# A change to a kernel

A Trainium2 kernel in raw Bass. Each change is traced through the code before it is run; then its result is given, and at the end why.

## The inputs

From the reference program:

~~~python
kernel_name = 'mk_vit_tower_d2_tok_img1024_r4_e839d7'
~~~

The reference program's inputs, by name, type and shape:

~~~text
x: float32 [16, 3, 96, 96]
L0_tok_ln1_w: float32 [768]
L0_tok_ln1_b: float32 [768]
L0_tok_lin_w: float32 [768, 256]
L0_tok_lin_b: float32 [256]
L0_tok_ln2_w: float32 [256]
L0_tok_ln2_b: float32 [256]
L0_tok_pos_embedding: float32 [1, 37, 256]
L0_tok_cls_token: float32 [1, 1, 256]
L0_attn_Wq: float32 [256, 256]
L0_attn_bq: float32 [256]
L0_attn_Wkv: float32 [32, 256]
L0_attn_bkv: float32 [32]
L0_attn_Wo: float32 [256, 256]
L0_attn_bo: float32 [256]
L0_ffn_gate_w: float32 [256, 8]
L0_ffn_gate_bias: float32 [8]
L0_ffn_w_gate: float32 [8, 256, 128]
L0_ffn_w_up: float32 [8, 256, 128]
L0_ffn_w_down: float32 [8, 128, 256]
L0_ffn_sw_gate: float32 [256, 256]
L0_ffn_sw_up: float32 [256, 256]
L0_ffn_sw_down: float32 [256, 256]
L1_attn_Wq: float32 [256, 256]
L1_attn_bq: float32 [256]
L1_attn_Wk: float32 [256, 256]
L1_attn_Wv: float32 [256, 256]
L1_attn_bv: float32 [256]
L1_attn_Wo: float32 [256, 256]
L1_attn_bo: float32 [256]
L1_attn_lna_w: float32 [256]
L1_attn_lnc_w: float32 [16]
L1_attn_lnd_w: float32 [16]
L1_attn_Wlq: float32 [16, 16]
L1_attn_blq: float32 [16]
L1_attn_Wlk: float32 [16, 16]
L1_attn_blk: float32 [16]
L1_attn_Wlv: float32 [16, 16]
L1_attn_blv: float32 [16]
L1_attn_temp: float32 []
L1_attn_threshold: float32 []
L1_attn_factor: float32 []
L1_ffn_w_gate: float32 [768, 256]
L1_ffn_w_up: float32 [768, 256]
L1_ffn_w_down: float32 [256, 768]
~~~

## The kernel

This version passes the check below. Parts that the changes do not touch are left out, as marked.

~~~python
from contextlib import ExitStack
import concourse.bass as bass
from concourse import mybir
F32 = mybir.dt.float32
ALU = mybir.AluOpType
ACT = mybir.ActivationFunctionType
AX = mybir.AxisListType
P = 128
B = 16
NG = 6
T = NG * NG + 1
PS = 16
# ... lines 13 to 15 left out
HD = 16
NH = 8
NT = B * T
TT = 5
# ... lines 20 to 35 left out
NB = D // BLK
EPS = 1e-5
SM = HD ** -0.5
MAGIC = 1.5 * 2.0 ** 23
QA = 32767.0
QWT = 7.0
TINY = 1e-12
HP = NT // 2
TF = 2 * NH
# ... lines 45 to 51 stand in the diff
def fills():
    f = []
    for t in range(TT):
        f.append((("ad", t), "act"))
    for g in range(2):
        for k in range(6):
            f.append((("xp", k, g), "act" if k % 2 else "dve"))
    for i in range(3):
        f.append((("y", i), "dve"))
    for n in ("q0", "o0", "v1", "o1"):
        f.append((("wT", n), "act"))
    f.append((("wkvT",), "act"))
    f.append((("wl",), "dve"))
    f.append((("wn",), "dve"))
    f.append((("bl",), "dve"))
    f.append((("bq",), "act"))
    for i in range(3):
        f.append((("xT", 0, i), "act"))
    f.append((("k0",), "dve"))
    for g in range(6):
        f.append((("q0", g), "act" if g % 2 else "dve"))
    f.append((("v0",), "dve"))
    for u in range(2):
        f.extend((("S", u, j), "dve") for j in range(4))
    f.extend((("pw", n), "act") for n in range(2))
    f.extend((("wc", n), "act") for n in ("q", 1, 2, 3))
    f.append((("cst",), "act"))
    for u in range(2):
        f.extend((("PT", u, t), "act" if u == 0 or t % 2 == 0 else "dve") for t in range(RT))
        if u:
            f.append((("wo", 0, 0), "dve"))
        f.extend((("PV", u, g), "act") for g in range(2))
    f.extend((("wo", 0, j), "dve") for j in range(1, 3))
    for i in range(3):
        f.append((("xT", 1, i), "act"))
    f.extend((("lg", c), "act") for c in range(2))
    f.append((("lgT",), "act"))
    for e in range(NX + 1):
        if e < NX:
            for c in range(2):
                f.append((("g", e, c), "act"))
                f.append((("u", e, c), "dve"))
        if 1 <= e <= NE or e == NX:
            for i in range(3):
                f.append((("d", min(e - 1, NE), i), "dve"))
    f.extend((("fw", n), "dve" if n % 2 else "act") for n in range(9))
# ... lines 98 to 117 stand in the diff
        if a == 1:
            f.append((("nc", "k", 3, 0), "act"))
        if a == 3:
            f.append((("df",), "dve"))
        f.extend((("O", a, u), "dve") for u in us)
        if a == 1:
            f.append((("nc", "k", 3, 1), "act"))
        f.extend((("OT", a, u), "dve") for u in us)
        if a < 3:
            f.extend((("nc", "q", a + 1, u), "dve") for u in us)
        if a == 1:
            f.extend((("nv", 3, u), "act") for u in us)
    f.extend((("out", 3, u), "dve") for u in us)
    for i in range(3):
        f.append((("wo", 1, i), "dve"))
    f.extend(max_fills(0))
    for i in range(3):
        f.append((("xT", 3, i), "act"))
    for w in ("ga", "up"):
        for o in range(FC):
            for c in range(2):
                f.append(((w, o, c), "act"))
                if (w, o) == ("up", 0):
                    f.append((("mxT" if c == 0 else "mxB", 1), "dve"))
    f.extend(max_fills(2))
    f.extend(max_fills(3))
    f.extend(max_fills(4))
    for t in range(TT):
        f.append((("dn", t), "dve"))
# ... lines 147 to 160 left out
def build(nc, i, out):
    with ExitStack() as ctx:
        def sb(name, *shape):
            return ctx.enter_context(nc.sbuf_tensor(name, list(shape), F32))
        def sem(name):
            return ctx.enter_context(nc.semaphore(name))
# ... lines 167 to 207 left out
        fvalsT = cut(small, KD * B * P).rearrange("p (u m n) -> p u m n", u=2, m=B)
# ... lines 209 to 214 left out
        composed = {"q": wT["q1"], 1: wT["k1"], 2: k_two, 3: k_three}
# ... lines 216 to 228 left out
        turned_heads = cur[:, 0:2 * CF].rearrange("p (u t) -> p u t", u=2)
        xc = cur[:, 2 * CF:4 * CF].rearrange("p (k u t) -> p k u t", k=KD, u=2)
        v_tok = cur[:, 4 * CF:6 * CF].rearrange("p (u n) -> p u n", u=2)
        hid = cur[:, 0:3 * NT].rearrange("p (n t) -> p n t", n=3)
        passes = sb("passes", P, NG * D)
        pass_out = [passes[:, n * KD * CF:(n + 1) * KD * CF].rearrange("p (k t) -> p k t", k=KD) for n in range(2)]
        q_base = passes[:, 4 * CF:6 * CF].rearrange("p (u t) -> p u t", u=2)
        squares_n = qT[:, 0:2 * (2 * CF + TF)].rearrange("p (u t) -> p u t", u=2)
# ... lines 237 to 239 left out
        cen_all = sb("cen", P, NR * CF)
        cen = cen_all[:, :].rearrange("p (n t) -> p n t", n=NR)
        silu = cen_all[:, 0:2 * HP].rearrange("p (c t) -> p c t", c=2)
        sqr_all = sb("sqr", P, NR * CF)
        sqr = sqr_all[:, :].rearrange("p (n t) -> p n t", n=NR)
        r_lin, r_ln2w, r_ln2b = (sqr_all[:, n * D:(n + 1) * D] for n in range(3))
        rsd_all = sb("rsd", P, NR * CF)
# ... lines 247 to 254 left out
        fprobs, fheads = (probs_all[:, n * 2 * CF:(n + 1) * 2 * CF].rearrange(
            "p (u t) -> p u t", u=2) for n in range(2))
        queries_n = sb("queries_n", P, 2, 2 * CF + TF)
        fprobsT = sb("fprobsT", P, 2, 2 * CF + TF)
# ... lines 259 to 265 left out
        head_of = sb("head_of", P, NH)
# ... lines 267 to 272 left out
        nhalf = sb("nhalf", P, 8)
# ... lines 274 to 290 left out
        q_w = sb("q_w", P, 3)
        k_w = sb("k_w", P, 3, NH)
        temps = sb("temps", P, 4, 3)
        r_bo = [sb("r_bo0", P, D), sb("r_bo1", P, D)]
        r_gb = sb("r_gb", P, NE)
        gate_w = sb("gate_w", P, KD, NE)
        st = sb("st", P, 18, 6)
        mv = sb("mv", P, NG, 2)
        var = sb("var", P, 8)
# ... lines 300 to 307 stand in the diff
        route = sb("route", P, TT, NE)
        bs = sb("bs", P, 3, FC * NB)
        bi = sb("bi", P, 3, FC * NB)
        mx = sb("mx", P, 8)
        gmx = sb("gmx", 1, 8)
        part = sb("part", P, 2 * FC)
        qs = sb("qs", P, 6, 2)
        dfs = sb("dfs", P, 8)
        banks = [ctx.enter_context(nc.psum_tensor(f"bank{n}", [P, 512], F32)) for n in range(8)]
# ... lines 317 to 325 left out
        rstd_ready = sem("rstd_ready")
# ... lines 327 to 334 left out
        xn_ready = sem("xn_ready")
        exp_done = sem("exp_done")
        root_done = sem("root_done")
        keys_rooted = sem("keys_rooted")
        keys_normed_dve = sem("keys_normed_dve")
        keys_normed_pool = sem("keys_normed_pool")
        keys_squared = sem("keys_squared")
        fkeys_spread = sem("fkeys_spread")
        fkeys_spread_dve = sem("fkeys_spread_dve")
# ... lines 344 to 349 stand in the diff
        fexp_done = sem("fexp_done")
        image_rows_ready = sem("image_rows_ready")
        fw_ready = sem("fw_ready")
        mx_ready = sem("mx_ready")
        wl8_ready = sem("wl8_ready")
        gate_ready = sem("gate_ready")
        temps_ready = sem("temps_ready")
        temps_rooted = sem("temps_rooted")
        sig_done = sem("sig_done")
# ... lines 359 to 370 left out
        def emptied(eng, key):
            who, nth = NTH[key]
            eng.wait_ge(emptied_by[who], nth)
        def bank_of(key):
            return banks[FILL[key] % 8]
        def take(eng, key):
            filled(eng, key)
            return bank_of(key)
# ... lines 379 to 384 left out
        def _(sp):
# ... lines 386 to 401 left out
            for col, v in ((c_bk0, kv[0:HD]), (c_lnc, i["L1_attn_lnc_w"]), (c_lnd, i["L1_attn_lnd_w"])):
                sp.dma_start(col, v.unsqueeze(0).to_broadcast([NH, HD]).unsqueeze(2)).then_inc(cols_in, 16)
# ... lines 404 to 429 left out
        def _(pool):
            links = [0]
            def link(ins):
                links[0] += 1
                ins.then_inc(pool_chain, 1)
                pool.wait_ge(pool_chain, links[0])
            pool.memset(ident[:, :], 0.0)
            pool.memset(head_of[:, :], 1.0)
# ... lines 438 to 440 left out
            pool.memset(eps_c[:, :], EPS)
            pool.memset(nhalf[:, :], -0.5)
# ... lines 443 to 449 left out
            pool.affine_select(out=head_of[:, :], in_=head_of[:, :], compare_op=ALU.is_ge, fill=0.0, base=0,
# ... lines 451 to 453 left out
            link(pool.affine_select(out=head_of[:, :], in_=head_of[:, :], compare_op=ALU.is_ge, fill=0.0, base=HD - 1,
# ... lines 455 to 457 left out
            pool.tensor_copy(token_of, ident[0:T, 0:T].unsqueeze(1).to_broadcast([T, B, T]))
# ... lines 459 to 463 left out
            def inverse_root(rows, cols):
                roots[0] += 1
                pool.wait_ge(var_ready, roots[0])
                pool.tensor_tensor(rstd[0:rows, cols], var[0:rows, cols], nhalf[0:rows, cols], ALU.pow).then_inc(rstd_ready, 1)
# ... lines 468 to 470 left out
            pool.wait_ge(rstd_ready, 1)
            w = NG - 1
            for c in range(NC):
                ins = pool.tensor_scalar(po[:, w, c, :, :], pv[:, c, :, w, :], mv[0:96, w, 0:1], rstd[0:96, w:w + 1],
# ... lines 475 to 480 left out
            pool.tensor_tensor(temps[:, 0, :], temps[:, 3, :], nhalf[:, 0:3], ALU.pow).then_inc(temps_rooted, 1)
# ... lines 482 to 487 left out
            for h_ in range(2):
                ins = pool.tensor_tensor(vals[0:G3, :, :, h_, h_ * HD:(h_ + 1) * HD],
                                         vb[:, :, :].unsqueeze(2).to_broadcast([G3, 6, 3, HD]),
                                         slot_of[:, :].unsqueeze(1).unsqueeze(3).to_broadcast([G3, 6, 3, HD]), ALU.mult)
            ins.then_inc(vals_ready, 1)
            for u in range(2):
                for j in range(4):
                    pool.wait_ge(sums_ready, 4 * u + j + 1)
                    v = probs[:, u, :, 2 * j:2 * j + 2, :]
                    pool.tensor_tensor(v, v, row_sum[:, u, j].unsqueeze(3).to_broadcast([P, RT, 2, T]),
                                       ALU.mult).then_inc(probs_ready, 1)
            inverse_root(P, slice(0, TT))
            filled(pool, ("wo", 0, 2))
# ... lines 501 to 511 stand in the diff
                emptied(pool, ("xT", 2, j))
            for k in range(KD):
                ins = pool.tensor_copy(xc[:, k].rearrange("p u (b t) -> p (u b) t", t=TF),
                                       xT[:, k, 0:NT].rearrange("p (b t) -> p b t", t=T)[:, :, 0:TF])
            ins.then_inc(x_compact, 1)
            def spread(a, u, heads_):
                keys = keys_n[:, u, 0:CF].rearrange("p (m k) -> p m k", m=B)
                for n in heads_:
                    ins = pool.tensor_scalar(fkeys[a - 1][:, u, :, n, :], keys, k_w[:, a - 1, n:n + 1], 1.0, ALU.mult, ALU.mult)
                ins.then_inc(fkeys_spread, 1)
# ... lines 522 to 527 stand in the diff
                    pool.wait_ge(fkeys_spread, KEYS[a - 1, u] + 1)
                    pool.wait_ge(fkeys_spread_dve, KEYS[a - 1, u] + 1)
                    pool.tensor_tensor(keys_n[:, u, 0:CF], cen[:, KEYS[a, u] - 2, :], rsd[:, KEYS[a, u] % NR, :],
                                       ALU.mult).then_inc(keys_normed_pool, 1)
                for u in range(2):
                    pool.wait_ge(keys_normed_pool, KEYS[a, u] - 1)
                    spread(a, u, range(POOL_HEADS[a - 1]))
            roots[0] += 1
            inverse_root(P, slice(0, TT))
            n = FC * NT // 3
# ... lines 538 to 545 left out
        def _(act):
            links = [0]
            def link(ins):
                links[0] += 1
                ins.then_inc(act_chain, 1)
                act.wait_ge(act_chain, links[0])
            def empty(ins):
                ins.then_inc(emptied_by["act"], 1)
# ... lines 554 to 560 left out
            for n, name in enumerate(("lq", "lk", "lv")):
                act.dma_start(wl[:, n, :], i["L1_attn_W" + name]).then_inc(attn_w_in, 16)
                act.dma_start(blr[:, n:n + 1], i["L1_attn_b" + name].unsqueeze(1), allow_slow_non_contiguous=True).then_inc(attn_w_in, 16)
            act.dma_start(gate_w[:, :, :], i["L0_ffn_gate_w"].rearrange("(k p) e -> p k e", p=P)).then_inc(attn_w_in, 16)
            for t in range(TT):
                n = P if t < TT - 1 else LAST
                b = take(act, ("ad", t))
                empty(act.copy(addend[0:n, t, :], b[0:n, 0:D + 1]))
            act.wait_ge(cols_in, 16 * N_COLS)
            for g in range(2):
                for k in range(1, 6, 2):
                    b = take(act, ("xp", k, g))
                    empty(act.activation(patch_columns(k, g), patches_turned(b),
                                         ACT.Identity, scale=c_ln1w[:, k:k + 1], bias=c_ln1b[:, k:k + 1]))
            for n in ("q0", "o0", "v1", "o1"):
                b = take(act, ("wT", n))
                empty(act.copy(wT[n].rearrange("p k o -> p (k o)"), b[:, :]))
            b = take(act, ("wkvT",))
            empty(act.copy(wkvT.rearrange("p k n d -> p (k n d)"), b[:, 0:4 * HD]))
            b = take(act, ("bq",))
            empty(act.copy(bqh[:, :], b[:, 0:2 * NH]))
            def turned(n, scales=None, js=range(3)):
                for j in js:
                    b = take(act, ("xT", n, j))
                    tiles = 2 if j < 2 else 1
                    for k in range(KD):
                        dst = xT[:, k, 2 * j * P:(2 * j + tiles) * P].rearrange("p (t c) -> p t c", c=P)
                        src = b[:, 0:tiles * D].rearrange("p (t k c) -> p t k c", k=KD, c=P)[:, :, k, :]
                        if scales is None:
                            ins = act.copy(dst, src)
# ... lines 591 to 608 left out
            def probs_turned(u, t):
                b = take(act, ("PT", u, t))
                n = min(P, R - t * P)
                empty(act.copy(probsT[u][:, :, t * P:t * P + n], b[0:G3, 0:3 * P].rearrange("p (g r) -> p g r", g=3)[:, :, 0:n]))
            def heads_out(u, g):
                b = take(act, ("PV", u, g))
                m = CB * u + 4 * g
                empty(act.copy(attT[:, :, m * T:(m + 4) * T].rearrange("p i (b t) -> p b i t", t=T),
                               b[:, 0:8 * T].rearrange("p (b i t) -> p b i t", b=4, i=2)))
            def powers(n):
                b = take(act, ("pw", n))
                empty(act.copy(wlT[:, 5 + 3 * n:8 + 3 * n, :].rearrange("p m n -> p (m n)"), b[:, 0:3 * P]))
            def composed_weights(n):
                b = take(act, ("wc", n))
                empty(act.mul(composed[n].rearrange("p k o -> p (k o)"), b[:, :], KSCALE))
            def constants():
                b = take(act, ("cst",))
                act.activation(cst[:, 0:6], b[:, 0:6], ACT.Identity, bias=bl[:, 2:3])
                act.copy(cst[:, 6:10], b[:, 6:10])
                act.activation(cst[:, 11:13], b[:, 11:13], ACT.Identity, bias=bl[:, 1:2])
                act.copy(cst[:, 10:11], bl[:, 1:2])
# ... lines 630 to 651 left out
            def weight_turned(n):
                w, j = n // 3, n % 3
                b = take(act, ("fw", n))
                if w < 2:
                    empty(act.copy(fT[w][:, :, j * D:(j + 1) * D], b[:, :].rearrange("p (k o) -> p k o", k=KD)))
                else:
                    empty(act.copy(fT[2][:, 2 * j:2 * j + 2, :], b[:, :].rearrange("p (c o) -> p c o", c=2)))
            turned(1)
            for c in range(2):
                b = take(act, ("lg", c))
                empty(act.copy(logits[:, c * NP // 2:(c + 1) * NP // 2], b[0:NE, 0:NP // 2]))
# ... lines 663 to 677 left out
            def keys_squared_(a, u):
                b = take(act, ("nc", "k", a, u))
                bias = c_keys[:, a - 1:a]
                if a > 1:
                    act.activation(cen[:, KEYS[a, u] - 2, :], b[:, 0:CF], ACT.Identity, bias=bias)
                if a == 3:
                    act.wait_ge(keys_rooted, KEYS[1, u] + 1)
                empty(act.activation(sqr[:, KEYS[a, u] % NR, :], b[:, 0:CF], ACT.Square, bias=bias))
            def keys_root(a, u):
                b = take(act, ("nv", a, u))
                v = rsd[:, KEYS[a, u] % NR, :]
                if a == 3:
                    act.wait_ge(keys_normed_dve, u + 1)
                empty(act.activation(v, b[:, 0:CF], ACT.Ln, bias=eps_c[:, 0:1]))
                emptied(act, ("nv", a, u))
                act.activation(v, v, ACT.Exp, scale=-0.5).then_inc(keys_rooted, 1)
# ... lines 694 to 700 left out
            def queries_root(a):
# ... lines 702 to 707 left out
                act.activation(v, v, ACT.Exp, scale=-0.5).then_inc(q_rooted, 1)
# ... lines 709 to 711 left out
            def fprobs_turned(a, u):
# ... lines 713 to 715 left out
                for f in range(KD):
                    ins = act.copy(fprobsT[:, u, TF + f * CF:TF + (f + 1) * CF].rearrange("p (b c) -> p b c", b=CB)[:, :, 0:TF],
                                   b[:, 0:CF].rearrange("p (b f t) -> p b f t", b=CB, f=KD)[:, :, f, :])
# ... lines 719 to 726 left out
                for f in range(KD):
                    ins = act.activation(pass_out[a - 1][:, u, f * P:(f + 1) * P], b[:, f * P:(f + 1) * P], ACT.Identity,
                                         bias=c_heads[:, a - 1, f:f + 1])
                empty(ins)
            for u in us:
                keys_squared_(1, u)
            for u in us:
                keys_root(1, u)
            act.wait_ge(squares_cleared, 1)
# ... lines 736 to 744 stand in the diff
                    for u in us:
# ... lines 746 to 751 stand in the diff
                    keys_squared_(3, 0)
                if a < 3:
                    for u in us:
                        next_base(a, u)
                if a == 1:
                    keys_squared_(3, 1)
                if a < 3:
                    for u in us:
                        queries_squared(a + 1, u)
                if a == 1:
                    for u in us:
                        keys_root(3, u)
            turned(3)
            for w, dst in (("ga", gate), ("up", up)):
                for o in range(FC):
                    for c in range(2):
                        b = take(act, (w, o, c))
                        empty(act.copy(dst[:, o * NT + c * HP:o * NT + (c + 1) * HP], b[:, 0:HP]))
                    if w == "up" and o % 2:
                        n = slice((o // 2) * FC * NT // 3, (o // 2 + 1) * FC * NT // 3)
                        act.wait_ge(gate_ready, o // 2 + 1)
                        link(act.activation(sig[:, n], gate[:, n], ACT.Sigmoid, scale=qs[:, 1, 0:1]))
                        act.activation(sig[:, n], sig[:, n], ACT.Identity, scale=65536.0,
                                       bias=magic_c[:, 0:1]).then_inc(sig_done, 1)
            act.wait_ge(up_scaled, 1)
            for n in range(3):
                v = up[:, n * FC * NT // 3:(n + 1) * FC * NT // 3]
                link(act.activation(v, v, ACT.Identity, scale=qs[:, 2, 1:2], bias=magic_c[:, 0:1]))
# ... lines 780 to 782 left out
            link(act.activation(v, v, ACT.Identity, scale=qs[:, 3, 1:2], bias=magic_c[:, 0:1]))
            act.activation(v, v, ACT.Identity, bias=magic_c[:, 1:2]).then_inc(silu_on_grid, 1)
        @block.vector
        def _(dve):
            links = [0]
            def link(ins):
                links[0] += 1
                ins.then_inc(dve_chain, 1)
                dve.wait_ge(dve_chain, links[0])
            def empty(ins):
                ins.then_inc(emptied_by["dve"], 1)
# ... lines 794 to 796 left out
            def variance_given(ins, between=None):
                roots[0] += 1
                ins.then_inc(var_ready, 1)
                if between:
                    between()
                dve.wait_ge(rstd_ready, roots[0])
# ... lines 803 to 812 left out
                dve.tensor_copy(first[:, 0:1], ident[0:T, 0:1]).then_inc(table_ready, 1)
            def statistics(ts):
                for t in ts:
                    ins = dve.bn_stats(st[:, t, :], h[:, t, :])
                return ins
            def layer_norm(n, stats, between=None):
                link(stats)
                for t in range(TT):
                    ins = dve.bn_aggr(mv[:, t, :], st[:, t, :])
# ... lines 822 to 828 stand in the diff
            def tiles_of(j):
                return range(2 * j, min(2 * j + 2, TT))
            pv = img[0:96, :].rearrange("p (c line n q) -> p c line n q", c=NC, line=PS, n=NG)
            for c in range(NC):
                dve.wait_ge(images_in[c], 16)
                for w in range(NG):
                    ins = dve.bn_stats(st[0:96, 3 * w + c, :], pv[:, c, :, w, :])
            link(ins)
            for w in range(NG):
                ins = dve.bn_aggr(mv[0:96, w, :], st[0:96, 3 * w:3 * w + 3, :].rearrange("p a b -> p (a b)"))
            link(ins)
            variance_given(dve.tensor_scalar(var[0:96, 0:NG], mv[0:96, :, 1], EPS, None, ALU.add), make_table)
            po = patches[0:96, :].rearrange("p (n c line q) -> p n c line q", n=NG, c=NC, line=PS)
            for w in range(NG - 1):
                for c in range(NC):
                    ins = dve.tensor_scalar(po[:, w, c, :, :], pv[:, c, :, w, :], mv[0:96, w, 0:1], rstd[0:96, w:w + 1],
# ... lines 845 to 848 left out
            dve.tensor_scalar(mean_m[:, :, :], head_of[:, :].unsqueeze(2).to_broadcast([P, NH, HD]), 1.0 / HD, None, ALU.mult)
            id16 = ident[0:HD, 0:HD].unsqueeze(1).to_broadcast([HD, NH, HD])
# ... lines 851 to 866 left out
            dve.tensor_copy(bq8[:, :, :], bq16[:, :].unsqueeze(1).to_broadcast([2 * NH, NH, HD]))
            dve.tensor_copy(wl8[:, :, :, :], wl[:, :, :].unsqueeze(2).to_broadcast([HD, 3, NH, HD])).then_inc(wl8_ready, 1)
            for j in range(3):
# ... lines 870 to 873 left out
                empty(dve.tensor_tensor(v, b[0:n, 0:len(ts) * D].rearrange("p (t n) -> p t n", t=len(ts)),
                                        r_lin[0:n, :].unsqueeze(1).to_broadcast([n, len(ts), D]), ALU.add))
# ... lines 876 to 879 left out
                for t in ts:
                    ins = dve.bn_aggr(mv[0:n, t, :], st[0:n, t, :])
                link(ins)
                variance_given(dve.tensor_scalar(var[0:n, cs], mv[0:n, cs, 1], EPS, None, ALU.add))
                emptied(dve, ("ad", ts[-1]))
                link(dve.tensor_tensor(masked[0:n, cs], rstd[0:n, cs], addend[0:n, cs, D], ALU.mult))
                for t in ts:
                    ins = dve.tensor_scalar(h[0:n, t, :], h[0:n, t, :], mv[0:n, t, 0:1], masked[0:n, t:t + 1],
                                            ALU.subtract, ALU.mult)
                link(ins)
                link(dve.tensor_tensor(v, v, r_ln2w[0:n, :].unsqueeze(1).to_broadcast([n, len(ts), D]), ALU.mult))
# ... lines 891 to 894 left out
            empty(dve.tensor_tensor(wlT[:, 0:4, :].rearrange("p m (h d) -> p m h d", h=NH),
                                    b[:, :].rearrange("p (m h d) -> p m h d", m=4, h=NH),
                                    head_of[:, :].unsqueeze(1).unsqueeze(3).to_broadcast([P, 4, NH, HD]), ALU.mult))
            b = take(dve, ("wn",))
            empty(dve.tensor_tensor(wlT[:, 4, :].rearrange("p (h d) -> p h d", h=NH), b[:, 0:P].rearrange("p (h d) -> p h d", h=NH),
                                    head_of[:, :].unsqueeze(2).to_broadcast([P, NH, HD]), ALU.mult))
# ... lines 901 to 908 left out
            for a in range(3):
                dve.tensor_scalar(k_w[:, a, :], head_of[:, :], q_w[:, a:a + 1], None, ALU.mult)
            dve.tensor_scalar(c_hbq1, c_bq1, KSCALE, None, ALU.mult).then_inc(scales_in_use, 1)
            link(dve.tensor_reduce(image_rows16[:, :, :], ident.rearrange("p (j s k) -> p s k j", j=4, s=2), AX.X, ALU.add))
            dve.tensor_copy(image_rows[:, :, :, :],
                            image_rows16[:, :, :].unsqueeze(2).to_broadcast([P, 2, NH, TF])).then_inc(image_rows_ready, 1)
            def add_projection(n):
                dve.wait_ge(xn_ready, TT * (1 if n == 0 else 3))
                dve.tensor_tensor(h[:, 0:TT - 1, :], h[:, 0:TT - 1, :],
                                  r_bo[n][:, :].unsqueeze(1).to_broadcast([P, TT - 1, D]), ALU.add)
# ... lines 919 to 930 left out
            def scores(u, j):
                b = take(dve, ("S", u, j))[:, 0:RT * 2 * T].rearrange("p (t s k) -> p t s k", t=RT, s=2)
                link(dve.tensor_reduce(row_max[:, u, j], b, AX.X, ALU.max))
                empty(dve.tensor_tensor(probs[:, u, :, 2 * j:2 * j + 2, :], b,
                                        row_max[:, u, j].unsqueeze(3).to_broadcast([P, RT, 2, T]), ALU.subtract))
# ... lines 936 to 948 left out
            for g in range(0, 6, 2):
                b = take(dve, ("q0", g))
                ns = slice(3 * g, 3 * g + 3)
                empty(dve.tensor_tensor(qT_bth[:, ns], b[:, 0:12 * T].rearrange("p (n b t) -> p n b t", n=3, b=4),
                                        bqh[:, ns].unsqueeze(2).unsqueeze(3).to_broadcast([P, 3, 4, T]), ALU.add))
            b = take(dve, ("v0",))[:, 0:6 * HD].rearrange("p (u g d) -> p u g d", u=2, g=3)
            bv = bv_row[:, :].unsqueeze(1).unsqueeze(1)
            v = vb.rearrange("p (u g) d -> p u g d", u=2)
            link(dve.memset(vb[64:G3, :, :], 0.0))
            link(dve.tensor_tensor(v[:, :, 0:2, :], b[0:G3, :, 0:2, :], bv[0:G3].to_broadcast([G3, 2, 2, HD]), ALU.add))
            ins = dve.tensor_tensor(v[0:2 * T, :, 2, :], b[0:2 * T, :, 2, :],
                                    bv_row[0:2 * T, :].unsqueeze(1).to_broadcast([2 * T, 2, HD]), ALU.add)
# ... lines 961 to 976 left out
            def dequantise(w, step):
                v = fraw[w].rearrange("p (n k) -> p n k", k=BLK)
                s_ = bs[:, w, :].unsqueeze(2).to_broadcast([P, FC * NB, BLK])
                i_ = bi[:, w, :].unsqueeze(2).to_broadcast([P, FC * NB, BLK])
# ... lines 981 to 1000 left out
            def top2(values, rank, n):
                other = values.unsqueeze(2).to_broadcast([P, TT, n, n])
                own = values.unsqueeze(3).to_broadcast([P, TT, n, n])
# ... lines 1004 to 1006 left out
                link(dve.tensor_tensor(gb, gb, low[:, 0:n, 0:n].unsqueeze(1).to_broadcast([P, TT, n, n]), ALU.mult))
# ... lines 1008 to 1010 left out
            link(dve.tensor_tensor(sfc, sc[:, :, :], r_gb[:, :].unsqueeze(1).to_broadcast([P, TT, NE]), ALU.add))
# ... lines 1012 to 1014 left out
            link(dve.tensor_tensor(tmp.rearrange("p t (g j) -> p t g j", j=2), pair,
                                   grk.unsqueeze(3).to_broadcast([P, TT, 4, 2]), ALU.mult))
# ... lines 1017 to 1021 left out
            link(dve.tensor_tensor(route[:, :, :], route[:, :, :], den.unsqueeze(2).to_broadcast([P, TT, NE]), ALU.mult))
# ... lines 1023 to 1078 left out
            def queries(a, u):
                b = take(dve, ("nc", "q", a, u))
                if a == 1:
                    dst = queries_n[:, u, TF:].rearrange("p (f b t) -> p f b t", f=KD, t=2 * TF)[:, :, :, 0:TF]
                    empty(dve.tensor_tensor(dst, b[:, 0:CF].rearrange("p (f b t) -> p f b t", f=KD, t=TF),
                                            c_q1.unsqueeze(2).unsqueeze(3).to_broadcast([P, KD, CB, TF]), ALU.add))
                else:
                    dve.wait_ge(q_base_ready, 2 * (a - 2) + u + 1)
                    dve.wait_ge(q_squared, 2 * (a - 2) + u + 1)
                    empty(dve.tensor_tensor(padded(queries_n, u), b[:, 0:CF].rearrange("p (m t) -> p m t", t=TF),
                                            q_base[:, u, :].rearrange("p (m t) -> p m t", t=TF), ALU.add))
            def keys_over_heads(a, u):
                lo = POOL_HEADS[a - 1]
                dve.tensor_tensor(fkeys[a - 1][:, u, :, lo:NH, :],
                                  keys_n[:, u, 0:CF].rearrange("p (m k) -> p m k", m=B).unsqueeze(2).to_broadcast([P, B, NH - lo, TF]),
                                  k_w[:, a - 1, lo:NH].unsqueeze(1).unsqueeze(3).to_broadcast([P, B, NH - lo, TF]),
                                  ALU.mult).then_inc(fkeys_spread_dve, 1)
            def values_spread(u, j):
                b = take(dve, ("vr", u, j))
                empty(dve.tensor_tensor(fvalsT[:, u, 4 * j:4 * j + 4, :].rearrange("p m (h d) -> p m h d", h=NH),
                                        b[:, :].rearrange("p (m h d) -> p m h d", m=4, h=NH),
                                        head_of[:, :].unsqueeze(1).unsqueeze(3).to_broadcast([P, 4, NH, HD]), ALU.mult))
# ... lines 1101 to 1104 left out
                link(dve.tensor_scalar(dfs[:, 2:3], dfs[:, 1:2], c_fac, c_thr, ALU.mult, ALU.add))
                link(dve.tensor_tensor(dfs[:, 3:4], dfs[:, 1:2], dfs[:, 2:3], ALU.is_lt))
                link(dve.tensor_scalar(dfs[:, 4:5], dfs[:, 3:4], -1.0, 1.0, ALU.mult, ALU.add))
                link(dve.tensor_scalar(c_late[:, :], c_heads[:, 2, :], dfs[:, 4:5], None, ALU.mult))
                for f in range(KD):
                    v = pass_out[1][:, :, f * P:(f + 1) * P]
                    ins = dve.tensor_scalar(v, v, dfs[:, 3:4], c_late[:, f:f + 1], ALU.mult, ALU.add)
                link(ins)
            emptied(dve, ("cst",))
# ... lines 1114 to 1131 stand in the diff
                b = take(dve, ("fS", a, u))[:, 0:CF].rearrange("p (n k) -> p n k", k=TF)
                v = fprobs[:, u, :].rearrange("p (n k) -> p n k", k=TF)
                link(dve.tensor_reduce(fmax[:, u, :], b, AX.X, ALU.max))
                link(dve.tensor_tensor(v, b, fmax[:, u, :].unsqueeze(2).to_broadcast([P, B, TF]), ALU.subtract))
            def rooted(a, u):
                dve.wait_ge(q_rooted, a)
                v = fprobs[:, u, :].rearrange("p (n k) -> p n k", k=TF)
                empty(dve.tensor_tensor(v, v, q_root[:, u, :].unsqueeze(2).to_broadcast([P, B, TF]), ALU.mult))
            for a in (1, 2, 3):
                for u in us:
                    softmax_into(a, u)
# ... lines 1143 to 1150 stand in the diff
                    d = pass_out[0]
                    link(dve.tensor_tensor(d[:, :, :], pass_out[1][:, :, :], d[:, :, :], ALU.subtract))
                    dve.tensor_reduce(dfs[:, 0:1], d[:, :, :], AX.XY, ALU.add, apply_absolute_value=True).then_inc(df_ready, 1)
                for u in us:
                    dve.wait_ge(fexp_done, 2 * (a - 1) + u + 1)
                    v = fprobs[:, u, :].rearrange("p (n k) -> p n k", k=TF)
                    link(dve.tensor_reduce(fsum[:, u, :], v, AX.X, ALU.add))
# ... lines 1158 to 1165 stand in the diff
                        keys_over_heads(a + 1, u)
                else:
                    convergence()
                for u in us:
                    if a > 1:
                        filled(dve, ("OT", a - 1, u))
                    b = take(dve, ("O", a, u))
                    empty(dve.tensor_tensor(fheads[:, u, :].rearrange("p (n k) -> p n k", k=HD),
                                            b[:, 0:CF].rearrange("p (n k) -> p n k", k=HD),
                                            fsum[:, u, :].unsqueeze(2).to_broadcast([P, B, HD]), ALU.mult))
                for u in us:
                    if a > 1:
                        filled(dve, ("out", a - 1, u))
                    b = take(dve, ("OT", a, u))[:, 0:CF].rearrange("p (b f t) -> p f b t", b=CB, f=KD)
# ... lines 1180 to 1210 left out
            def scale(n):
# ... lines 1212 to 1237 left out
            link(scale_from(1, scale(0)))
# ... lines 1239 to 1241 left out
            dve.tensor_tensor(qs[:, 5, 0:1], scale(1), two_16[:, :], ALU.mult)
            dve.tensor_tensor(qs[:, 5, 1:2], scale(1), two_16[:, :], ALU.mult)
            for o in range(0, FC - 2):
                bank_maxima("up", up, o)
            for n, (s_, g_) in enumerate(zip(thirds(sig), thirds(gate))):
# ... lines 1247 to 1258 left out
                if n == 1:
                    scale_from(2, scale(0)).then_inc(up_scaled, 1)
# ... lines 1261 to 1270 left out
            dve.tensor_tensor(qs[:, 5, 1:2], scale(3), scale(2), ALU.mult)
# ... lines 1272 to 1293 left out
        def _(pe):
# ... lines 1295 to 1370 left out
            def turn(n, ready, awake=0):
                for j in range(3):
                    b = fill(("xT", n, j))
                    if j == 0:
                        keep_awake(b, awake)
                    for t in range(2 * j, min(2 * j + 2, TT)):
                        pe.wait_ge(xn_ready, (ready - 1) * TT + t + 1)
                        for k in range(KD):
                            at_ = (t % 2) * D + k * P
                            ins = pe.transpose(b[:, at_:at_ + P], xn[:, t, k * P:(k + 1) * P], ident[:, :])
                    full(ins)
# ... lines 1382 to 1385 left out
            turn(0, 1, awake=6)
# ... lines 1387 to 1464 left out
            q_, k_, v_, nk, nv = range(5)
            emptied(pe, ("wn",))
            for n in range(2):
# ... lines 1468 to 1470 left out
                for m, (left, right) in enumerate(((nk, KEY_POWER[n]), (nv, (OWN, TWICE)[n]), (nv, (q_, INTO_Q[0])[n]))):
# ... lines 1472 to 1483 left out
            blk, blv = bl[:, 3:4], bl[:, 2:3].to_broadcast([P, KD])
# ... lines 1485 to 1515 left out
            turn(1, 2, awake=6)
# ... lines 1517 to 1537 left out
            for e in range(NX + 1):
                if e < NX:
                    for c in range(2):
                        cols_ = slice(c * HP, (c + 1) * HP)
                        if e < NE:
                            columns(("g", e, c), lambda k: w_eg[:, k, e, :], cols_)
                            columns(("u", e, c), lambda k: w_eu[:, k, e, :], cols_)
                        else:
                            part_ = slice((e - NE) * P, (e - NE + 1) * P)
                            columns(("g", e, c), lambda k: w_sg[:, k, part_], cols_)
                            columns(("u", e, c), lambda k: w_su[:, k, part_], cols_)
                if 1 <= e <= NE or e == NX:
# ... lines 1550 to 1556 stand in the diff
            xf = xT[:, :, 0:NT].rearrange("p k (b t) -> p k b t", t=T)
            def projection(key, w):
                u = key[-1]
                b = fill(key)
                for f in range(KD):
                    ins = product(b[:, f * P:(f + 1) * P].rearrange("p (b t) -> p b t", t=TF),
                                  [(w[:, k, f * P:(f + 1) * P], xf[:, k, u * CB:(u + 1) * CB, 0:TF]) for k in range(KD)])
                full(ins)
            def variance(a, u):
                emptied(pe, ("nc", "k", a, u))
                b = fill(("nv", a, u))
# ... lines 1568 to 1575 stand in the diff
                        ins = product(b[:, s * D:(s + 1) * D], [(image_rows[rows, s, :, :].rearrange("p h k -> p (h k)"), v_tok[rows, u, :])])
                    full(ins)
            def logits_of(a, u):
                pe.wait_ge(fkeys_spread, KEYS[a, u] + 1)
                pe.wait_ge(fkeys_spread_dve, KEYS[a, u] + 1)
                emptied(pe, ("nc", "q", a, u))
                b = fill(("fS", a, u))
                for im in range(CB):
                    g, n = im % 4, im // 4
                    ins = product(b[32 * g:32 * g + 32, n * P:(n + 1) * P],
                                  [(queries_n[:, u, 32 * m + TF * (1 - f):32 * m + TF * (1 - f) + 32],
                                    fkeys[a - 1][:, u, m, :, :].rearrange("p h k -> p (h k)"))
# ... lines 1588 to 1593 stand in the diff
                    for n in range(2):
                        at_ = 32 * 4 * n
                        ins = product(b[:, u * B + n * NH:u * B + (n + 1) * NH],
                                      [(squares_n[:, u, at_ + 32 * CB * f + TF * (1 - f):at_ + 32 * CB * f + TF * (1 - f) + P],
                                        mean_m[:, :, 0]) for f in range(KD)])
                full(ins)
            def heads_through(a, u, m):
# ... lines 1601 to 1630 stand in the diff
                for u in us:
                    pe.wait_ge(fexp_done, 2 * (a - 1) + u + 1)
                    b = fill(("fPT", a, u))
                    for n in range(2):
                        ins = pe.transpose(b[:, n * P:(n + 1) * P], fprobs[:, u, n * P:(n + 1) * P], ident[:, :])
                    full(ins)
                if a == 1:
                    projection(("nc", "k", 3, 0), composed[3])
                if a == 3:
                    pe.wait_ge(df_ready, 1)
                    b = fill(("df",))
# ... lines 1642 to 1649 stand in the diff
                        ins = product(b[32 * g:32 * g + 32, n * P:(n + 1) * P],
                                      [(fprobsT[:, u, 32 * m + TF * (1 - f):32 * m + TF * (1 - f) + 32], fvalsT[:, u, 2 * im + f, :])
                                       for f, m in ((0, im), (1, CB + im))])
                    full(ins)
                if a == 1:
                    projection(("nc", "k", 3, 1), composed[3])
                for u in us:
                    emptied(pe, ("O", a, u))
                    b = fill(("OT", a, u))
# ... lines 1659 to 1661 left out
                if a < 3:
                    for u in us:
                        emptied(pe, ("OT", a, u))
                        b = fill(("nc", "q", a + 1, u))
                        full(product(b[:, 0:CF], [(wlT[:, INTO_Q[a - 1], :], turned_heads[:, u, :])]))
                if a == 1:
                    for u in us:
                        variance(3, u)
# ... lines 1670 to 1675 left out
            def maximum_turned(n, awake=0):
                b = fill(("mxT", n))
                keep_awake(b, awake)
# ... lines 1679 to 1684 left out
            def maximum(n, awake=0):
                maximum_turned(n, awake)
                maximum_spread(n)
            maximum(0, awake=8)
            turn(3, 5)
# ... lines 1690 to 1697 left out
            for n in (2, 3, 4):
                maximum(n, awake=18 if n == 4 else 0)
# ... lines 1700 to 1730 left out
~~~

## The check

Each version is built for the chip and then run in the instruction-level simulator with its race detector on. The run must end, and the outputs must be finite and agree with the reference within bounds. A version can fail by a data race, a semaphore race, a deadlock, NaN or inf, wrong values, a read of memory that it has not written, or a refusal by the build. The simulator fills memory that was never written with NaN and refuses most reads of bytes that still belong to an earlier tile. The race detector takes semaphore waits and drains, with what follows from them, as order. Queue order serves between TensorE's matmuls and transposes, except in the row-tile case below; on another engine it does not order a compute instruction's write after an earlier compute instruction's read, whatever the distance. It also counts as data races, when nothing orders them, two engines on one PSUM bank and 32-partition quadrant, reads included; two matmuls from different row tiles of one tiling mode into one bank and quadrant; and two Pool instructions in which different Q7 cores both read or both write the same 16 partitions, the cores being counted from each operand's start partition. A wait on an engine's compute instruction covers its earlier compute instructions. Most reads of SBUF or PSUM bytes last written under another tensor's name are refused, padding included.

## Change 1, to the kernel above

~~~diff
--- before.py
+++ after.py
@@ -45,7 +45,7 @@
 CF = B * TF
 DEQUANTISE = [()] + [tuple((k // 5, k % 5) for k in range(5 * e // 3, 5 * (e + 1) // 3)) for e in range(9)] + [()]
 KSCALE = HD ** -0.25
-POOL_HEADS = (3, 5, 5)
+POOL_HEADS = (2, 5, 5)
 N_CONSTS = 1
 N_COLS = 2 * NC + 4 + 4 + 3
 N_ATTN_W = 6 + 1 + 6 + 1
@@ -98,20 +98,20 @@
     for i in range(3):
         f.append((("xT", 2, i), "dve" if i == 1 else "act"))
     us = range(2)
-    f.extend((("nc", "q", 1, u), "dve") for u in us)
     f.extend((("nc", "k", 1, u), "act") for u in us)
-    f.extend((("vt", u), "dve") for u in us)
-    f.extend((("nv", 1, u), "act") for u in us)
-    f.extend((("nc", "k", 2, u), "act") for u in us)
-    f.extend((("vr", 0, j), "dve") for j in range(2))
-    f.extend((("nv", 2, u), "act") for u in us)
+    for u in us:
+        f.append((("nc", "q", 1, u), "dve"))
+        f.append((("nv", 1, u), "act"))
+    f.extend((("vt", u), "act") for u in us)
     for a in (1, 2, 3):
         f.append((("fS", a, 0), "dve"))
         f.append((("fV", a), "act"))
         f.append((("fS", a, 1), "dve"))
         if a == 1:
-            f.extend((("vr", 0, j), "dve") for j in range(2, 4))
-            f.extend((("vr", 1, j), "dve") for j in range(4))
+            f.extend((("vr", 0, j), "dve") for j in range(4))
+            f.extend((("nc", "k", 2, u), "act") for u in us)
+            f.extend((("vr", 1, j), "act") for j in range(4))
+            f.extend((("nv", 2, u), "act") for u in us)
         else:
             f.extend((("out", a - 1, u), "act") for u in us)
         f.extend((("fPT", a, u), "act") for u in us)
@@ -300,8 +300,6 @@
         rstd = sb("rstd", P, 8)
         masked = sb("masked", P, 8)
         first = sb("first", T, 2)
-        root = sb("root", P, TT)
-        root2 = sb("root2", P, TT)
         logits = probs_all[0:NE, 0:NP]
         sc = sb("sc", P, TT, NE)
         rt = sb("rt", P, 6, TT * NE)
@@ -344,6 +342,7 @@
         attT_cleared = sem("attT_cleared")
         squares_cleared = sem("squares_cleared")
         x_compact = sem("x_compact")
+        values_masked = sem("values_masked")
         q_squared = sem("q_squared")
         q_rooted = sem("q_rooted")
         q_base_ready = sem("q_base_ready")
@@ -501,11 +500,7 @@
             pool.memset(att[:, :], 0.0).then_inc(attT_cleared, 1)
             pool.memset(squares_n[:, :, :], 0.0).then_inc(squares_cleared, 1)
             pool.wait_ge(var_ready, roots[0] + 1)
-            link(pool.tensor_tensor(root[:, :], var[:, 0:TT], nhalf[:, 0:TT], ALU.pow))
-            link(pool.tensor_tensor(root2[:, :], root[:, :], root[:, :], ALU.mult))
-            link(pool.tensor_scalar(root2[:, :], root2[:, :], -EPS, 1.0 + EPS, ALU.mult, ALU.add))
-            link(pool.tensor_tensor(root2[:, :], root2[:, :], nhalf[:, 0:TT], ALU.pow))
-            pool.tensor_tensor(rstd[:, 0:TT], root[:, :], root2[:, :], ALU.mult).then_inc(rstd_ready, 1)
+            pool.tensor_tensor(rstd[:, 0:TT], var[:, 0:TT], nhalf[:, 0:TT], ALU.pow).then_inc(rstd_ready, 1)
             pool.wait_ge(scales_in_use, 1)
             filled(pool, ("d", NE, 2))
             for j in range(3):
@@ -522,6 +517,11 @@
             for u in range(2):
                 pool.wait_ge(keys_normed_dve, u + 1)
                 spread(1, u, range(POOL_HEADS[0]))
+            for j in range(4):
+                emptied(pool, ("vr", 1, j))
+                v = fvalsT[:, 1, 4 * j:4 * j + 4, :].rearrange("p m (h d) -> p m h d", h=NH)
+                pool.tensor_tensor(v, v, head_of[:, :].unsqueeze(1).unsqueeze(3).to_broadcast([P, 4, NH, HD]),
+                                   ALU.mult).then_inc(values_masked, 1)
             for a in (2, 3):
                 for u in range(2):
                     pool.wait_ge(keys_rooted, KEYS[a, u] + 1)
@@ -736,9 +736,8 @@
             for u in us:
                 queries_squared(1, u)
             for u in us:
-                keys_squared_(2, u)
-            for u in us:
-                keys_root(2, u)
+                b = take(act, ("vt", u))
+                empty(act.copy(v_tok[:, u, :], b[:, 0:CF]))
             for a in (1, 2, 3):
                 queries_root(a)
                 if a > 1:
@@ -746,6 +745,15 @@
                         passed(a - 1, u)
                 for u in us:
                     exponentials(a, u)
+                if a == 1:
+                    for u in us:
+                        keys_squared_(2, u)
+                    for j in range(4):
+                        b = take(act, ("vr", 1, j))
+                        ins = act.copy(fvalsT[:, 1, 4 * j:4 * j + 4, :].rearrange("p m c -> p (m c)"), b[:, :])
+                        empty(ins)
+                    for u in us:
+                        keys_root(2, u)
                 for u in us:
                     fprobs_turned(a, u)
                 if a == 1:
@@ -822,7 +830,8 @@
                 link(ins)
                 if n > 2:
                     dve.wait_ge(xn_ready, (n - 2) * TT)
-                variance_given(dve.tensor_scalar(var[:, 0:TT], mv[:, 0:TT, 1], EPS, None, ALU.add), between)
+                scale, shift = (1.0 + EPS, EPS * EPS) if n == 4 else (1.0, EPS)
+                variance_given(dve.tensor_scalar(var[:, 0:TT], mv[:, 0:TT, 1], scale, shift, ALU.mult, ALU.add), between)
                 for t in range(TT):
                     dve.tensor_scalar(xn[:, t, :], h[:, t, :], mv[:, t, 0:1], rstd[:, t:t + 1],
                                       ALU.subtract, ALU.mult).then_inc(xn_ready, 1)
@@ -1114,18 +1123,15 @@
             dve.wait_ge(consts_ready, N_CONSTS)
             for u in us:
                 queries(1, u)
-            for u in us:
-                b = take(dve, ("vt", u))
-                empty(dve.tensor_copy(v_tok[:, u, :], b[:, 0:CF]))
-            for u in us:
+            def keys_normed(u):
                 dve.wait_ge(keys_rooted, u + 1)
                 b = bank_of(("nc", "k", 1, u))
                 dve.scalar_tensor_tensor(out=keys_n[:, u, 0:CF], in0=b[:, 0:CF], scalar=c_keys[:, 0:1], in1=rsd[:, u, :],
                                          op0=ALU.add, op1=ALU.mult).then_inc(keys_normed_dve, 1)
                 dve.wait_ge(keys_normed_dve, u + 1)
                 keys_over_heads(1, u)
-            for j in range(2):
-                values_spread(0, j)
+            for u in us:
+                keys_normed(u)
             def softmax_into(a, u):
                 if a > 1:
                     filled(dve, ("fPT", a - 1, u))
@@ -1143,8 +1149,8 @@
                 for u in us:
                     rooted(a, u)
                 if a == 1:
-                    for u, j in ((0, 2), (0, 3), (1, 0)):
-                        values_spread(u, j)
+                    for j in range(2):
+                        values_spread(0, j)
                 if a == 3:
                     for u in us:
                         emptied(dve, ("out", 2, u))
@@ -1158,8 +1164,8 @@
                     ins = dve.reciprocal(fsum[:, u, :], fsum[:, u, :])
                 link(ins)
                 if a == 1:
-                    for j in range(1, 4):
-                        values_spread(1, j)
+                    for j in range(2, 4):
+                        values_spread(0, j)
                 if a < 3:
                     for u in us:
                         dve.wait_ge(keys_normed_pool, KEYS[a + 1, u] - 1)
@@ -1550,7 +1556,7 @@
                     down(min(e - 1, NE))
             for n in range(9):
                 weight_turned(n)
-            turn(2, 3)
+            turn(2, 3, awake=8)
             for j in range(3):
                 emptied(pe, ("xT", 2, j))
             us = range(2)
@@ -1568,8 +1574,6 @@
                 full(product(b[:, 0:CF], [(mean_m.rearrange("p h d -> p (h d)"), sqr[:, KEYS[a, u] % NR, :])]))
             def values_by_key(u, js):
                 for j in js:
-                    if u == 0 and j < 2:
-                        pe.wait_ge(keys_normed_dve, j + 1)
                     b = fill(("vr", u, j))
                     rows = slice(32 * j, 32 * j + 32)
                     for s in range(2):
@@ -1588,6 +1592,8 @@
                                    for f, m in ((0, im), (1, CB + im))])
                 full(ins)
             def query_variance(a):
+                if a == 1:
+                    pe.wait_ge(keys_normed_dve, 2)
                 b = fill(("fV", a))
                 for u in us:
                     pe.wait_ge(q_squared, 2 * (a - 1) + u + 1)
@@ -1601,30 +1607,28 @@
                 b = fill(("out", a, u))
                 full(product(b[:, 0:CF], [(wlT[:, m, :], turned_heads[:, u, :])]))
             for u in us:
+                projection(("nc", "k", 1, u), composed[1])
+            for u in us:
                 projection(("nc", "q", 1, u), composed["q"])
-            for u in us:
-                projection(("nc", "k", 1, u), composed[1])
+                variance(1, u)
             pe.wait_ge(x_compact, 1)
             for u in us:
                 b = fill(("vt", u))
                 full(product(b[:, 0:CF], [(xc[:, k, u, :], wT["v1"][:, k, :]) for k in range(KD)]))
-            for u in us:
-                variance(1, u)
-            for u in us:
-                projection(("nc", "k", 2, u), composed[2])
-            for u in us:
-                emptied(pe, ("vt", u))
-            pe.wait_ge(image_rows_ready, 1)
-            values_by_key(0, range(2))
-            for u in us:
-                variance(2, u)
             for a in (1, 2, 3):
                 logits_of(a, 0)
                 query_variance(a)
                 logits_of(a, 1)
                 if a == 1:
-                    values_by_key(0, range(2, 4))
+                    for u in us:
+                        emptied(pe, ("vt", u))
+                    pe.wait_ge(image_rows_ready, 1)
+                    values_by_key(0, range(4))
+                    for u in us:
+                        projection(("nc", "k", 2, u), composed[2])
                     values_by_key(1, range(4))
+                    for u in us:
+                        variance(2, u)
                 else:
                     for u in us:
                         heads_through(a - 1, u, (OWN, TWICE)[a - 2])
@@ -1642,8 +1646,10 @@
                     full(product(b[:, 0:1], [(ones[:, :], dfs[:, 0:1])]))
                 for u in us:
                     emptied(pe, ("fPT", a, u))
-                    if a == 1:
-                        emptied(pe, ("vr", u, 3))
+                    if a == 1 and u == 0:
+                        emptied(pe, ("vr", 0, 3))
+                    if a == 1 and u == 1:
+                        pe.wait_ge(values_masked, 4)
                     b = fill(("O", a, u))
                     for im in range(CB):
                         g, n = im % 4, im // 4
~~~

### Trace

1. The diff, hunk by hunk.
- `POOL_HEADS` (3,5,5)->(2,5,5): the split of `fkeys[0]` heads between Pool and Vector.
- `fills()`: new bank order; `vt` and `("vr",1,j)` go from dve to act, and `k 2` and `nv 2` move into a == 1.
- `root` and `root2` are dropped; semaphore `values_masked` is added.
- Pool: one `pow` for the third norm, and a mask loop on `fvalsT[:,1]`.
- ACT: copies `vt`; `keys_squared_(2)`, four `vr 1` copies and `keys_root(2)` follow the exponentials.
- Vector: scale and shift in `layer_norm`; `keys_normed(u)`; `values_spread` only for u=0.
- PE: `awake=8`, a new projection order, a wait on `keys_normed_dve` in `query_variance`, and `values_masked` before O.

2. Fill order against PE order, numbering from the first `k 1`. List: k1,0=0; k1,1=1; q,0=2; nv,0=3; q,1=4; nv,1=5; vt=6,7; fS,0=8; fV=9; fS,1=10; vr0=11..14; k2=15,16; vr1=17..20; nv2=21,22; fPT=23,24. PE runs projection k for both u, then (q, variance) per u, vt, `logits_of(1,0)`, `query_variance(1)`, `logits_of(1,1)`, `values_by_key(0, range(4))`, k2, `values_by_key(1, range(4))`, variance(2), fPT. The sequences agree. Old and new blocks both hold 20 fills before fPT beyond the three fS/fV ones, so later banks keep their numbers.

3. Do consumers empty in list order, as a per-engine count needs? ACT list: k1,k1,nv,nv,vt,vt,fV,k2,k2,vr1 x4,nv2,nv2,fPT. ACT code: `keys_squared_(1)`, `keys_root(1)`, two vt copies, `queries_root(1)`, `keys_squared_(2)`, four copies, `keys_root(2)`, `fprobs_turned`. Same. Vector list: q,q,fS,fS,vr0 x4. Code: `queries`, `rooted` twice, spread j 0,1, then 2,3. Same.

4. Suspicion: bank of k1 is read by Vector in `keys_normed` after ACT has already emptied it, and the old guard in `values_by_key` is gone. The bank of fill 0 is next used by fill 8, fS 1,0. `logits_of(1,0)` first waits `fkeys_spread_dve`, raised by `keys_over_heads(1,0)`, which sits behind `dve.wait_ge(keys_normed_dve, u + 1)`. The bank of fill 1 goes to fill 9, fV, and there `pe.wait_ge(keys_normed_dve, 2)` stands ahead of `fill`. Both readers are covered. ACT's read of the same bank precedes `keys_rooted`, on which Vector waits, so no two-engine collision occurs either.

5. Other reuses: 10<-2 q, 11<-3 nv, 12<-4 q, 13<-5, 14<-6 vt, 15<-7 vt, 16<-8 fS, 17<-9 fV, 18<-10 fS, 19<-11 and 20<-12 (spread 0,1), 21<-13 and 22<-14 (spread 2,3), 23<-15, 24<-16. Cycle? Spread 2,3 on Vector waits `fexp_done` 1 and 2, raised by ACT's exponentials. Those need `rooted`, which needs `q_rooted`, which needs fV; none needs fills past 10. ACT then needs k2 and vr1 (fills 15..20), needing only spreads 0,1, which precede the `fexp_done` waits. nv2 needs spreads 2,3, reachable. Vector's later wait on `keys_normed_pool` needs Pool after its mask loop, which needs only ACT's vr1 copies; then `keys_root(2)`. No loop closes.

6. Start of the chain: DVE `queries(1,u)` needs fills 2 and 4; variance(1,0) on PE waits for ACT's Square of k1,0, which needs fill 0 only. ACT's `squares_cleared` comes from Pool before the norm. vt waits `x_compact`, which Pool raises before `spread`. It runs.

7. Does moving variance(1) ahead of `pe.wait_ge(x_compact, 1)` lose an order? Formerly `keys_rooted` implied Pool's compaction was done; now Vector may write `keys_n` and `fkeys[0]` while Pool copies `xT` into `xc`. `xc` is `cur[:, 2CF:4CF]`, and `xT` must survive for k2 and k3. The lines placing `keys_n` and `fkeys` are left out; nothing printed puts them in either range. Pool's two memsets precede the `rstd_ready` increment that Vector waits on, so they remain ordered.

8. `v_tok` now written by ACT: `cur[4CF:6CF]` lies in `hid`, which the down matmuls read. ACT takes ("vt",u), filled by PE after these, and a wait covers PE's earlier instructions. Readers: PE waits `emptied(pe, ("vt", u))` before `values_by_key`, now on ACT's count. Ordered.

9. `fvalsT[:,1]`: ACT writes 4*P=512 columns from a bank in which s=0,1 fill two halves of D=256, so all is written. Pool waits `emptied(pool, ("vr", 1, j))`, raised by that copy, then multiplies in place: both operands SBUF, same shape as Vector's mask, all starting at partition 0, j slices disjoint. The Trainium skill's GPSIMD page bars Pool from PSUM; no PSUM operand here. PE waits `values_masked` 4 at u=1 and vr 0,3 at u=0, and a == 1 alone needs it since later passes follow. The fourth increment covers the earlier three.

10. Row tiles: `rows = slice(32 * j, ...)` puts each vr in row tile j. Banks shared across row tiles: fill 11 (j=0) with 19 (j=2), 12 (j=1) with 20 (j=3). Each second fill waits for Vector's empty of the first, so no unordered pair.

11. Keys for a=2: `cen` slots 0,1, `sqr` slots 2,3, `rsd` 2,3; moved later only. `keys_squared_(3,0)` still comes after. Pool's rewrite of `keys_n` waits `fkeys_spread` and `fkeys_spread_dve`. Heads: Pool 0..1, Vector `lo`=2..7: all eight, disjoint.

12. Norm algebra. Old: (v+e)^-1/2 times (1+e-e/(v+e))^-1/2. The product's inverse square is (v+e)(1+e)-e = v(1+e)+e^2. New: `(1.0 + EPS, EPS * EPS)` with mult, add: identical. Is `n == 4` the norm that Pool doubled? Calls are left out; (n-2)*TT as the count of finished tiles makes the third xn generation n=4, and the `xn` that Vector scales by Pool's doubled root is read by `turn(2,3)`. Even a misplacement would shift a unit-order variance by about 1e-5. The local name `scale` does not disturb the later `def scale(n)`.

13. Dropped `root` links: the single `pow` reads `var` after `var_ready`; the rewrite of `rstd` is behind Vector's earlier reads through that wait. No printed line still names `root`. `awake=8` runs after `fill` of xT 2,0, as in `turn(1, 2, awake=6)`; the transposes follow.

14. Weighing: no printed line shows a fault. Riskiest new access is the reuse of the k1 banks by fS and fV while Vector may still read them; `pe.wait_ge(keys_normed_dve, 2)` with the `fkeys_spread_dve` wait closes it. Residual risk sits in the unseen placement of `fkeys` against the compaction. The forecast is a pass.

Verdict before the run: it passes the check (chance of passing: 84 in 100).

### Result

The version passed the check. It also gave the right result on a Trainium2 chip.

## Why change 1 passed

A near version failed with a data race:

~~~text
PsumBankConflict: PSUM bank conflict (core 0): PE WRITE(bank6) and the earlier DVE READ(bank6) both use PSUM bank 6, partitions 0-31, and nothing orders them: the earlier instruction is DVE instruction #317 and engine PE is only synchronized with DVE instructions through #316.
[cut]
~~~

From that version to this one:

~~~diff
--- before.py
+++ after.py
@@ -1593,4 +1593,6 @@
                 full(ins)
             def query_variance(a):
+                if a == 1:
+                    pe.wait_ge(keys_normed_dve, 2)
                 b = fill(("fV", a))
                 for u in us:
~~~

The likeliest place to break was the reuse of the two `("nc", "k", 1, u)` banks. ACT empties them by count, but Vector reads them again later: `keys_normed` does `b = bank_of(("nc", "k", 1, u))`, with no empty of its own. Eight fills on, `("fS", 1, 0)` takes the first bank and `("fV", 1)` the second.

For the first, `logits_of(1, 0)` waits on `fkeys_spread_dve`, raised by `keys_over_heads(1, 0)`, which follows that bank's read. For the second, the next Vector instruction is the unprotected read, and only `pe.wait_ge(keys_normed_dve, 2)` before `b = fill(("fV", a))` orders it.

The near version lacks exactly that wait. PE is synchronized through DVE #316, likely `keys_over_heads(1, 0)`; #317 is likely the `scalar_tensor_tensor` for u=1. The message names the bank and engines, not the source lines.

The removed `if u == 0 and j < 2` wait in `values_by_key` had served this purpose for the old fill order.

The deciding rule is in the message and in the Trainium skill's PSUM page: two engines must not touch one bank and quadrant together, reads included. The near version on a chip: not run.

The trace in hindsight. Step 4 decided it: by the numbering of step 2 it found fV on the bank of fill 1, and closed it with the added wait. The near run's message fits that pair. 

Recounted: 23 fills stand before fPT in both orders, 20 besides fS and fV, and the norm algebra gives v(1+e)+e^2 both ways.

Step 7 rested on the left-out placement of `keys_n` and `fkeys`; step 11 took `NR` and `KEYS` from left-out lines; step 9 took D=256 likewise. The pass settles the doubt of step 7 for the checker's race detector, and the chip run gave the right result.

To carry over. When a reordering of PSUM fills moves a bank's next use, check each consumer that reads the bank after its counted empty, and find the wait that orders that late read before the new fill.
